# A change to a kernel

A Trainium2 kernel in Tile. Each change is traced through the code before it is run; then its result is given, and at the end why.

## The inputs

The reference program's inputs, by name, type and shape:

~~~text
L0_attn_x: float32 [2, 1024, 512]
L0_attn_Wq: float32 [512, 512]
L0_attn_bq: float32 [512]
L0_attn_Bq: float32 [16, 512]
L0_attn_Aq: float32 [512, 16]
L0_attn_Wk: float32 [512, 512]
L0_attn_bk: float32 [512]
L0_attn_Bk: float32 [16, 512]
L0_attn_Ak: float32 [512, 16]
L0_attn_Wv: float32 [512, 512]
L0_attn_bv: float32 [512]
L0_attn_Bv: float32 [16, 512]
L0_attn_Av: float32 [512, 16]
L0_attn_Wo: float32 [512, 512]
L0_attn_bo: float32 [512]
L0_attn_Bo: float32 [16, 512]
L0_attn_Ao: float32 [512, 16]
L0_ffn_Wg: float32 [512, 8]
L0_ffn_W1: float32 [8, 512, 704]
L0_ffn_W3: float32 [8, 512, 704]
L0_ffn_W2: float32 [8, 704, 512]
L0_ffn_sw1: float32 [512, 704]
L0_ffn_sw3: float32 [512, 704]
L0_ffn_sw2: float32 [704, 512]
~~~

## The kernel

This version passes the check below. Parts that the changes do not touch are left out, as marked.

~~~python
from contextlib import ExitStack
from itertools import cycle
import concourse.bass as bass
import concourse.tile as tile
from concourse import mybir
from concourse.masks import make_identity
from concourse._compat import with_exitstack
F32 = mybir.dt.float32
F32R = mybir.dt.float32r
I32 = mybir.dt.int32
AF = mybir.ActivationFunctionType
ALU = mybir.AluOpType
AX = mybir.AxisListType
PSUM = bass.MemoryType.PSUM
# ... lines 15 to 50 stand in the diff
    def f(ap):
        return ap.bitcast(F32)
    const = ctx.enter_context(tc.tile_pool(name="const", bufs=1, side="left"))
    dram = ctx.enter_context(tc.tile_pool(name="dram", bufs=1, space=DRAM))
    x1p0 = ctx.enter_context(tc.tile_pool(name="x1p0", bufs=1, side="left"))
    x1a = x1p0.tile([P, 8, XW], F32, name="x1a")
    x1p1 = ctx.enter_context(tc.tile_pool(name="x1p1", bufs=1, side="right"))
    x1b = x1p1.tile([P, 8, XW], F32, name="x1b")
    ident = const.tile([P, P], F32, name="ident")
    make_identity(nc, ident)
    ones32 = const.tile([P, 32], F32, name="ones32")
    pool.memset(ones32, 1.0)
    bqk_sb = const.tile([P, 8], F32, name="bqk_sb")
    bo_bc = const.tile([P, D], F32, name="bo_bc")
    att_left = ExitStack()
    stk = att_left.enter_context(tc.tile_pool(name="stk", bufs=1, side="left"))
    mp_ = att_left.enter_context(tc.tile_pool(name="mp_", bufs=2, side="left"))
    att_right = ExitStack()
# ... lines 69 to 80 stand in the diff
            for g in range(NG):
                for hl in range(2):
                    qk_d[w, b, g, hl] = dram.tile([P, L], F32, name=f"qkd{w}{b}{g}{hl}")
    v_d = [dram.tile([L, D], F32, name=f"vd{b}") for b in range(B)]
    def load_k(g):
        kt = Ks[g % 2]
        for blk, hl in ((0, 0), (1, 1), (2, 0)):
            sp.dma_start(
# ... lines 89 to 94 stand in the diff
            sp.dma_start(
                out=f(Qs[u % 3][32 * blk : 32 * blk + 32]),
                in_=qk_d[0, g // NG, g % NG, hl].rearrange("(h p) t -> p h t", p=32)[
# ... lines 98 to 134 stand in the diff
        dve.tensor_tensor(ml, mp[0:16, 0:P], f(mh), ALU.subtract)
        for i, m_ in enumerate((mh, ml)):
            sp.dma_start(
                out=f(Qs[u % 3][96 + i : 97 + i, :, :]).rearrange(
                    "o h (q t) -> o (h q) t", t=P
                ),
                in_=f(m_),
            )
# ... lines 143 to 199 stand in the diff
            act.activation(oh, o, AF.Identity, bias=bias)
            dve.scalar_tensor_tensor(ol, o, bias, f(oh), ALU.add, ALU.subtract)
# ... lines 202 to 208 stand in the diff
                for lhs, rhs in ((hi, wh[2]), (lo, wh[2]), (hi, wl[2])):
                    pe.matmul(o, lhs, rhs[:, k, :], start=n == 0, stop=n == 11)
                    n += 1
                    if n % 6 == 0:
                        pre_s1(tb)
            vv = next(vv_s)
            dve.tensor_tensor(vv, o, bv_bc, ALU.add)
            r0 = (tb % 2) * 512 + t4 * P
            sp.dma_start(out=v_d[tb // 2][r0 : r0 + P, :], in_=vv)
        pre = iter(range(2 * LEAD))
# ... lines 219 to 246 stand in the diff
                load_q(1)
                load_k(1)
                load_q(2)
    po, rt, xts = {}, {}, {}
    NB = T // 256
    def p3(nm, side):
# ... lines 253 to 259 stand in the diff
            po['flx'].tile([P, KC, 256], F32R, name=f"xth{nm}", tag="xth", bufs=XTB),
            po['flx'].tile([P, KC, 256], F32R, name=f"xtl{nm}", tag="xtl", bufs=XTB),
        )
    def xpose(xt, half, row, nm):
        tp = bank(f"tp{nm}_{half}", "tp", 2)
        for k in range(KC):
            pe.transpose(tp[:, k * P : k * P + P], row[:, k * P : k * P + P], ident)
        cs = slice(half * P, half * P + P)
        tv = tp.rearrange("p (k t) -> p k t", k=KC)
        act.copy(xt[0][:, :, cs], tv)
        dve.tensor_tensor(xt[1][:, :, cs], tv, f(xt[0][:, :, cs]), ALU.subtract)
    def router_setup():
        fl = po["fl"]
        wgf = fl.tile([P, KC, E], F32, name="wgf")
        sp.dma_start(out=wgf, in_=wg)
        wgr = fl.tile([P, KC, 2, 2 * E], F32R, name="wgr")
        pool.memset(f(wgr), 0.0)
        act.copy(wgr[:, :, 0, 0:E], wgf)
        dve.tensor_tensor(wgr[:, :, 0, E : 2 * E], wgf, f(wgr[:, :, 0, 0:E]), ALU.subtract)
        act.copy(wgr[:, :, 1, 0:E], wgf)
# ... lines 280 to 294 left out
        tokid = fl.tile([P, NT], I32, name="tokid")
        pool.iota(tokid, pattern=[[P, NT]], base=0, channel_multiplier=1)
        for b in range(B):
            pool.tensor_copy(
                x1[b][:, :, D + 1 : D + 2].bitcast(I32),
# ... lines 300 to 303 left out
        for e in range(E):
            pool.memset(erow[:, :, e : e + 1], float(CAP * e))
            pool.memset(efirst[:, :, e : e + 1], float(E - e))
# ... lines 307 to 309 left out
    def logits_a(blk):
        xt = xts[blk]
        lp = bank(f"lg{blk}", "tp", 2)
        n = 0
        for k in range(KC):
            for q in range(2):
                pe.matmul(
                    lp[0 : 2 * E, 0:256], rt["wgr"][:, k, q, :], xt[q][:, k, :],
                    start=n == 0, stop=n == 7,
                )
                n += 1
        lss[blk] = po["fl"].tile([2 * E, 256], F32, name=f"ls{blk}", tag="ls", bufs=2)
        act.copy(lss[blk], lp[0 : 2 * E, 0:256])
    def logits_b(blk):
        lt = bank(f"lt{blk}", "tp", 2)
        for hf in range(2):
            pe.matmul(
                lt[:, hf * E : hf * E + E], lss[blk][:, hf * P : hf * P + P], rt["fold"],
                start=True, stop=True,
            )
        dve.tensor_copy(
            rt["lg"][:, 2 * blk : 2 * blk + 2, :],
            lt[:, 0 : 2 * E].rearrange("p (t e) -> p t e", e=E),
        )
    def prep_block(blk):
        xts[blk] = new_xt(f"s{blk}")
        for hf in range(2):
            i = blk * 2 + hf
            xpose(xts[blk], hf, x1[i // 8][:, i % 8, 0:D], f"s{blk}")
    wchunk, wraw = {}, {}
    def w13_load(e, c):
        w = 512 if c == 5 else 1024
        if e < 0:
            raw = po["frw"].tile([P, 2, 512], F32, name=f"w13r{c}", tag="w13r", bufs=RB)
        else:
            n = (e * 6 + c) % 7
            raw = x1[n // 4][:, n % 4 * 2 : n % 4 * 2 + 2, 0:D]
        raw = raw[:, : w // 512, :]
        src = s13 if e < 0 else w13[e]
        sp.dma_start(
            out=raw, in_=src[:, c * 1024 : c * 1024 + w].rearrange("p (a b) -> p a b", b=512)
        )
        wraw[e, c] = raw
    def w13_split(e, c):
        raw = wraw[e, c]
# ... lines 355 to 361 stand in the diff
        st = small.tile([P, 6], F32, name=f"st{nm}", tag="lnst", bufs=2)
        mv = small.tile([P, 2], F32, name=f"mv{nm}", tag="lnmv", bufs=2)
        sc = small.tile([P, 4], F32, name=f"sc{nm}", tag="lnsc", bufs=2)
        dve.bn_stats(st, src)
# ... lines 366 to 412 stand in the diff
            if kc == 0:
                avs[u] = avp.tile([P, 512], F32, name=f"av{u}", tag="av")
            for h in range(4):
                pe.matmul(
                    avs[u][32 * h : 32 * h + 32, :],
                    vts[g][:, kc, 32 * h : 32 * h + 32],
                    pts[t, h // 2][:, h % 2, :],
                    start=kc == 0,
                    stop=kc == 7,
                    skip_group_check=True,
                )
            for pr in range(2):
# ... lines 425 to 431 stand in the diff
            avt = ap.tile([P, 512], F32, name=f"avt{u}", tag="avt", bufs=2)
            act.copy(avt, avs[u])
            sm = one.tile([P, 512], F32, name=f"sm{u}", tag="one")
            parts = [lambda h, k_=k_: pts[u * 8 + k_, h // 2][:, h % 2, :] for k_ in DIRECT]
            parts.append(lambda h: accs[u, h // 2][:, h % 2, :])
            for i, pf in enumerate(parts):
                for h in range(4):
                    pe.matmul(
                        sm[32 * h : 32 * h + 32, :],
                        ones32,
                        pf(h),
                        start=i == 0,
# ... lines 444 to 449 stand in the diff
            rd = dram.tile([4, 512], F32, name=f"rd{u}")
            sp.dma_start(out=sd, in_=rc[0:P:32, :])
            r16 = ap.tile([P, 16], F32, name=f"r16_{u}", tag="r16", bufs=1)
            sp.dma_start(out=r16, in_=sd.rearrange("h (j c) -> (h j) c", c=16))
            dve.reciprocal(r16, r16)
            sp.dma_start(out=rd.rearrange("h (j c) -> (h j) c", c=16), in_=r16)
            rc = ap.tile([P, 512], F32, name=f"rb{u}", tag="rb", bufs=1)
            for h in range(4):
                sp.dma_start(
                    out=rc[32 * h : 32 * h + 32, :],
# ... lines 460 to 487 stand in the diff
                lo = at_l[:, k, i * P : i * P + P]
# ... lines 489 to 499 stand in the diff
                if u >= 1 and u + 2 < NU:
# ... lines 501 to 548 stand in the diff
    ps = ctx.enter_context(tc.tile_pool(name="ps3", bufs=1, space=PSUM, reuse_waits="tile"))
    po["ps"] = ps
    fl = po["fl"]
    lg, upper, onesq, erow, efirst = (rt[n] for n in ("lg", "upper", "onesq", "erow", "efirst"))
    slot_i = fl.tile([P, NT], I32, name="slot_i")
    xd_d = dram.tile([T, XW], F32, name="xd_d")
    bs_d = dram.tile([T, D], F32, name="bs_d")
    ctx.enter_context(tc.manual_schedule(engines=MAN3))
    def w2_load(e, c):
        if e < 0:
            raw = fr.tile([P, 512], F32, name=f"w2r{c}", tag="bt", bufs=BTB)
        else:
            raw = fr.tile([P, 512], F32, name=f"w2r{e}_{c}", tag="w2r", bufs=4)
        src = s2 if e < 0 else w2[e]
        sp.dma_start(out=raw, in_=src[:, c * 512 : c * 512 + 512])
        wraw[e, 6 + c] = raw
    def w2_split(e, c):
        raw = wraw[e, 6 + c]
        hl = fr.tile([P, 2, 512], F32R, name=f"w2s{e}_{c}", tag="w2s", bufs=6)
        act.copy(hl[:, 0, :], raw)
        pool.tensor_tensor(hl[:, 1, :], raw, f(hl[:, 0, :]), ALU.subtract)
        wchunk[e, 6 + c] = hl
    def ffn1(e, blk, xt, c):
        hp = bank(f"h{e}_{blk}_{c}", "hp", 3)
        wt = wchunk[e, c]
        nw = 1 if c == 5 else 2
        for j in range(nw):
            n = 0
            for k in range(KC):
                ws = [wt[:, q, (k * nw + j) * P : (k * nw + j) * P + P] for q in range(2)]
                for lhs, rhs in ((ws[0], xt[0]), (ws[0], xt[1]), (ws[1], xt[0])):
                    pe.matmul(
                        hp[:, j * 256 : j * 256 + 256], lhs, rhs[:, k, :],
# ... lines 582 to 584 left out
        hs = fr.tile([P, 2, 256], F32R, name=f"hs{e}_{blk}_{c}", tag="hs", bufs=7)
        sl = fr.tile([P, 256], F32, name=f"sl{e}_{blk}_{c}", tag="sl", bufs=2)
        if c < 5:
            act.activation(sl, hp[:, 0:256], AF.Silu)
            dve.tensor_tensor(sl, hp[:, 256:512], sl, ALU.mult)
            act.copy(hs[:, 0, :], sl)
            dve.tensor_tensor(hs[:, 1, :], sl, f(hs[:, 0, :]), ALU.subtract)
        else:
            act.activation(sl[64:128], hp[0:64, 0:256], AF.Silu)
            dve.tensor_tensor(sl[64:128], hp[64:128, 0:256], sl[64:128], ALU.mult)
            act.copy(hs[0:64, 0, :], sl[64:128])
            act.copy(hs[64:128, 1, :], sl[64:128])
            dve.tensor_tensor(
                hs[64:128, 0, :], sl[64:128], f(hs[64:128, 1, :]), ALU.subtract
            )
        return hs
    def ffn2(e, blk, hss, half):
        o = bank(f"y{e}_{blk}_{half}", "y", 2)
        cs = slice(half * P, half * P + P)
        n = 0
        for c in range(6):
            hs, wt = hss[c], wchunk[e, 6 + c]
            if c < 5:
                mm = (
                    (hs[:, 0, cs], wt[:, 0, :]),
                    (hs[:, 1, cs], wt[:, 0, :]),
                    (hs[:, 0, cs], wt[:, 1, :]),
                )
            else:
                mm = ((hs[:, 0, cs], wt[:, 0, :]), (hs[0:64, 0, cs], wt[0:64, 1, :]))
            for lhs, rhs in mm:
                pe.matmul(o, lhs, rhs, start=n == 0, stop=n == 16)
                n += 1
        return o
    def router():
        def t3(nm):
            return fl.tile([P, NT, E], F32, name=nm, tag="r3", bufs=5)
        def t2(nm):
            return fl.tile([P, NT], F32, name=nm)
        def t1(nm):
            return fl.tile([P, E], F32, name=nm)
# ... lines 626 to 628 left out
        mx, sm, gate = t2("mx"), t2("rsum"), t2("gate")
        dve.tensor_reduce(mx, lg, AX.X, ALU.max)
        ex = t3("ex")
        tt(ex, lg, bc(mx), ALU.subtract)
        act.activation(ex, ex, AF.Exp)
        dve.tensor_reduce(sm, ex, AX.X, ALU.add)
        dve.reciprocal(gate, sm)
        oh, fv = t3("oh"), t2("fv")
        tt(oh, lg, bc(mx), ALU.is_equal)
        tt(oh, oh, efirst, ALU.mult)
        dve.tensor_reduce(fv, oh, AX.X, ALU.max)
        tt(oh, efirst, bc(fv), ALU.is_equal)
        def prefix(dst, src, n, w, nm):
            yield
            pi = bank(f"pi{nm}", "tp", 2)
            pe.matmul(pi[:, : n * w], upper, src, start=True, stop=True)
            pt_ = bank(f"pt{nm}", "tp", 2)
            pe.matmul(pt_[:, : n * w], onesq, src, start=True, stop=True)
            a = fl.tile([P, n, w], F32, name=f"sca{nm}")
            c = fl.tile([P, n, w], F32, name=f"scb{nm}")
            dve.tensor_copy(a, pt_[:, : n * w].rearrange("p (t e) -> p t e", e=w))
            sh = 1
            while sh < n:
                dve.tensor_copy(c[:, :sh, :], a[:, :sh, :])
                tt(c[:, sh:, :], a[:, sh:, :], a[:, : n - sh, :], ALU.add)
# ... lines 654 to 657 left out
            tt(dst[:, 1:, :], piv[:, 1:, :], a[:, : n - 1, :], ALU.add)
            return a
        pos = t3("pos")
        tot = yield from prefix(pos, oh.rearrange("p t e -> p (t e)"), NT, E, "o")
        tt(pos, pos, oh, ALU.mult)
        ps1, keep, flat = t2("ps1"), t2("keep"), t2("flat")
        dve.tensor_reduce(ps1, pos, AX.X, ALU.add)
        dve.tensor_scalar(keep, ps1, float(CAP), None, ALU.is_le)
        tt(oh, oh, erow, ALU.mult)
        dve.tensor_reduce(flat, oh, AX.X, ALU.add)
        tt(flat, flat, ps1, ALU.add)
        for b in range(B):
            tt(
                x1[b][:, :, D : D + 1],
                gate[:, b * 8 : b * 8 + 8].rearrange("p (t o) -> p t o", o=1),
                keep[:, b * 8 : b * 8 + 8].rearrange("p (t o) -> p t o", o=1),
                ALU.mult,
            )
        drop, rank = t2("drop"), t2("rank")
        dve.tensor_scalar(drop, keep, -1.0, 1.0, ALU.mult, ALU.add)
        yield from prefix(
# ... lines 679 to 681 left out
        dve.tensor_scalar(filled, tot[:, NT - 1, :], float(CAP), None, ALU.min)
        ca, cb = t1("ca"), t1("cb")
        dve.memset(ca[:, 0:1], 0.0)
        dve.tensor_scalar(ca[:, 1:], filled[:, : E - 1], -1.0, float(CAP), ALU.mult, ALU.add)
        sh = 1
        while sh < E:
            dve.tensor_copy(cb[:, :sh], ca[:, :sh])
            tt(cb[:, sh:], ca[:, sh:], ca[:, : E - sh], ALU.add)
# ... lines 690 to 696 left out
        tt(
            ge, ge,
            filled.rearrange("p (o e) -> p o e", o=1).to_broadcast([P, NT, E]), ALU.mult,
        )
        ds_ = t2("dslot")
        dve.tensor_reduce(ds_, ge, AX.X, ALU.add)
        tt(ds_, ds_, rank, ALU.add)
        tt(flat, flat, ds_, ALU.subtract)
        tt(flat, flat, keep, ALU.mult)
        tt(flat, flat, ds_, ALU.add)
        dve.tensor_scalar(slot_i, flat, -1.0, None, ALU.add)
        for i in range(NT):
            pool.indirect_dma_start(
                out=xd_d,
                out_offset=bass.IndirectOffsetOnAxis(ap=slot_i[:, i : i + 1], axis=0),
# ... lines 712 to 714 left out
    def shared_out(blk, hss):
        for hf in range(2):
            i = blk * 2 + hf
            o = ffn2(-1, blk, hss, hf)
            bt = fr.tile([P, D], F32, name=f"bt{i}", tag="bt", bufs=BTB)
            dve.tensor_tensor(bt, o, x1[i // 8][:, i % 8, 0:D], ALU.add)
            sp.dma_start(out=bs_d[i * P : i * P + P, :], in_=bt)
    xrows, xte = {}, {}
    meta = fl.tile([P, 2 * E, 2], F32, name="meta")
    def load_rows(e):
        for hf in range(2):
            r0 = e * CAP + hf * P
            xd = fr.tile([P, D], F32, name=f"xd{e}{hf}", tag="xd", bufs=4)
            sp.dma_start(out=xd, in_=xd_d[r0 : r0 + P, 0:D])
            xrows[e, hf] = xd
    def prep_expert(e):
        xte[e] = new_xt(f"e{e}")
        for hf in range(2):
            xpose(xte[e], hf, xrows[e, hf], f"e{e}")
    bases = {}
    def load_base(j):
        bases[j] = fr.tile([P, D], F32, name=f"be{j}", tag="bt", bufs=BTB)
        pool.indirect_dma_start(
            out=bases[j],
            out_offset=None,
            in_=bs_d,
            in_offset=bass.IndirectOffsetOnAxis(ap=meta[:, j, 1:2].bitcast(I32), axis=0),
        )
    def expert_out(e, hss):
        for hf in range(2):
            o = ffn2(e, 0, hss, hf)
            j = 2 * e + hf
            bt = bases[j]
            dve.scalar_tensor_tensor(bt, o, meta[:, j, 0:1], bt, ALU.mult, ALU.add)
            layer_norm(bt, bt, fr, f"e{e}{hf}")
            pool.indirect_dma_start(
                out=out,
                out_offset=bass.IndirectOffsetOnAxis(
                    ap=meta[:, j, 1:2].bitcast(I32), axis=0
                ),
                in_=bt,
                in_offset=None,
            )
# ... lines 758 to 773 stand in the diff
        e = -1 if shared else st - NB
        nxt = e + 1 if st >= NB - 1 else None
        xt = xts[st] if shared else xte[e]
        hss = []
        for c in range(6):
            hss.append(ffn1(e, st if shared else 0, xt, c))
            if c == 1 and pend:
                pend()
            for fn, a_ in sched.get((st, c), ()):
                fn(a_)
            n = (st - NB + 1) * 6 + c
            if 0 <= n + AHEAD < E * 6:
                w13_load(*divmod(n + AHEAD, 6))
            if nxt is not None and nxt < E:
                if c == 0 and nxt + 1 < E:
                    load_rows(nxt + 1)
                if c == 3:
                    prep_expert(nxt)
                w13_split(nxt, c)
# ... lines 793 to 799 left out
        if st == NB - 3:
            sp.dma_start(out=meta, in_=xd_d[:, D : D + 2].rearrange("(j p) c -> p j c", p=P))
# ... lines 802 to 804 left out
        if shared:
            pend = lambda st=st, hss=hss: shared_out(st, hss)
        else:
            pend = lambda e=e, hss=hss: expert_out(e, hss)
    pend()
def kernel(**inputs):
    import numpy as np
    import concourse.bacc as bacc
    from concourse.bass_utils import run_bass_kernel_spmd
    g = lambda n: np.asarray(inputs[n])
    a = lambda n: g("L0_attn_" + n)
    m = lambda n: g("L0_ffn_" + n)
    def pack13(w1, w3):
        w1 = w1.reshape(KC, P, H).transpose(1, 0, 2)
        w3 = w3.reshape(KC, P, H).transpose(1, 0, 2)
        cs = []
        for c in range(6):
            s = slice(c * P, min(c * P + P, H))
            cs.append(np.concatenate([w1[:, :, s], w3[:, :, s]], axis=2).reshape(P, -1))
        return np.concatenate(cs, axis=1)
    def pack2(w):
# ... lines 826 to 831 stand in the diff
        "x": x,
# ... lines 833 to 840 stand in the diff
        "s13": pack13(m("sw1"), m("sw3")),
        "s2": pack2(m("sw2")),
    }
    nc = bacc.Bacc("TRN2", target_bir_lowering=False, num_devices=1)
    feeds, args = {}, []
    for n, v in arrays.items():
        v = np.ascontiguousarray(v)
        feeds[f"in_{n}_dram"] = v
        args.append(
            nc.dram_tensor(
                f"in_{n}_dram", v.shape, mybir.dt.from_np(v.dtype), kind="ExternalInput"
            ).ap()
        )
    o = nc.dram_tensor("out_0_dram", (T, D), F32, kind="ExternalOutput").ap()
    with tile.TileContext(nc) as tc:
        kernel_body(tc, *args, o)
    r = run_bass_kernel_spmd(nc, [feeds], core_ids=[0])
    return r.results[0]["out_0_dram"].reshape(B, L, D)
~~~

## The check

Each version is built for the chip and then run in the instruction-level simulator with its race detector on. The run must end, and the outputs must be finite and agree with the reference within bounds. A version can fail by a data race, a semaphore race, a deadlock, NaN or inf, wrong values, a read of memory that it has not written, or a refusal by the build. The simulator fills memory that was never written with NaN and refuses most reads of bytes that still belong to an earlier tile. Tile gives a tile its slot at its first write; tiles of one tag take their slots in the order in which the code first writes them, while other ready work may be reordered; a deadlock over slots is found when the kernel is built.

## Change 1, to the kernel above

~~~diff
--- before.py
+++ after.py
@@ -15,36 +15,51 @@
 DRAM = bass.MemoryType.DRAM
 P = 128
 B, L, D = 2, 1024, 512
+NU = 16
 T = B * L
 NH, HD = 16, 32
 NG = 4
 KC = D // P
 R = 16
+LR = 64 + R
 LORA = 0.5
 SCALE = HD ** -0.5
 E, CAP, H = 8, 256, 704
 EPS = 1e-5
-RSEED = 0x5F3759DF - 0x400000 + 0x40000000
+RSEED = 0x5F3759DF - (1 << 22) - (1 << 30)
 NT = T // P
-LEAD = 11
+LEAD = 12
 PTB = 11
 MAN1 = {mybir.EngineType.PE}
 MAN3 = {mybir.EngineType.PE}
-DIRECT = (3, 7)
-FIN = 1
-NRM = 7
+DIRECT = (7,)
+FIN = 2
+NRM = 6, 7
 XTB = 5
+ON_DVE = ((1, 0), (1, 1))
+OPROJ_AT = (64, 66, 68, 70, 73, 75, 77, 79)
 RB = 2
 BTB = 4
 AHEAD = 5
 W2_AT = {2: (0, 1), 3: (2,), 4: (3,), 5: (4, 5)}
-MPJ, MPP = 0, 3
+MPJ, MPP = 0, 1
+RDIR = NU - 2
+FINE, NRME = 1, 3
+DVE_END = tuple((i, j) for i in range(1, 7) for j in range(2))
+OPROJ1 = -4
+TAIL = "n s0 s1 s2 p0 o4 o5 s3 p1 o6 s4 o7 a0 s5".split()
+SCHED = {
+    (0, 1): "p2", (0, 2): "a1", (0, 3): "b0", (0, 4): "p3", (0, 5): "b1",
+    (1, 0): "a2 p4", (1, 1): "a3", (1, 2): "b2 a4", (1, 3): "b3 p5", (1, 4): "b4",
+    (1, 5): "a5 p6", (2, 1): "b5 a6", (2, 3): "b6", (2, 5): "p7",
+    (3, 1): "a7", (3, 2): "b7", (3, 3): "r0", (3, 5): "r1", (4, 1): "r2",
+}
 W13 = 5 * 1024 + 512
 W2W = 6 * 512
 XW = D + 2
 @with_exitstack
 def kernel_body(
-    ctx, tc, xT, x, wT, bqk, bvo, lB, lAT, wg, w13, w2, s13, s2, out
+    ctx, tc, xT, x, wT, bqk, bvo, lora, wg, w13, w2, s13, s2, out
 ):
     nc = tc.nc
     pe, act, dve, pool, sp = nc.tensor, nc.scalar, nc.vector, nc.gpsimd, nc.sync
@@ -69,12 +84,12 @@
     wop = att_right.enter_context(tc.tile_pool(name="wop", bufs=1, side="right"))
     one_ps = ExitStack()
     one = one_ps.enter_context(tc.tile_pool(name="one", bufs=3, space=PSUM))
+    avp = one_ps.enter_context(tc.tile_pool(name="avp", bufs=1, space=PSUM))
+    s1p = one_ps.enter_context(tc.tile_pool(name="s1p", bufs=2, space=PSUM))
     wo_h = wop.tile([P, KC, D], F32R, name="wo_h")
     wo_l = wop.tile([P, KC, D], F32R, name="wo_l")
     Ks = [stk.tile([98, 4, 1024], F32R, name=f"ks{i}") for i in range(2)]
     Qs = [stk.tile([98, 4, 512], F32R, name=f"qs{i}") for i in range(3)]
-    for k_ in Ks:
-        pool.memset(f(k_[96:98, :, :]), -1.0)
     qk_d = {}
     for w in range(2):
         for b in range(B):
@@ -89,6 +104,17 @@
                 out=f(kt[32 * blk : 32 * blk + 32]),
                 in_=qk_d[1, g // NG, g % NG, hl].rearrange("(h p) t -> p h t", p=32),
             )
+    def load_v(g):
+        if g < NG:
+            vts[g] = x1b[:, :, g * P : g * P + P]
+        else:
+            vts[g] = mp_.tile([P, 8, P], F32, name=f"vt{g}", tag="vt", bufs=2)
+        sp.dma_start(
+            out=vts[g],
+            in_=v_d[g // NG].rearrange("(c p) d -> p c d", p=P)[
+                :, :, (g % NG) * P : (g % NG) * P + P
+            ],
+        )
     def load_q(u):
         g, qb = u // 2, u % 2
         for blk, hl in ((0, 0), (1, 0), (2, 1)):
@@ -98,37 +124,33 @@
                     :, :, qb * 512 : qb * 512 + 512
                 ],
             )
-    NU = B * NG * 2
     mts, pts, avs, accs, vts = {}, {}, {}, {}, {}
     def s1_step(s, part=None):
         u, j = s // 8, s % 8
         g = u // 2
         if j == 0 and part in (None, 0):
-            mts[u] = mp_.tile([P, 32], F32, name=f"mt{u}", tag="mt", bufs=2)
+            mts[u] = mp_.tile([P, 16], F32, name=f"mt{u}", tag="mt", bufs=2)
         h = j // 2
-        for qt in (2 * (j % 2), 2 * (j % 2) + 1):
+        for half in range(2):
+            if part not in (None, half):
+                continue
+            qt = 2 * (j % 2) + half
+            s1 = s1p.tile([P, 2, 512], F32, name=f"s1_{u}_{h}_{qt}", tag="s1")
             for kh in range(2):
-                if part not in (None, 2 * (qt % 2) + kh):
-                    continue
-                s1 = one.tile([P, 512], F32, name=f"s1_{u}_{h}_{qt}_{kh}", tag="one")
                 pe.matmul(
-                    s1,
+                    s1[:, kh, :],
                     Qs[u % 3][0:96, h, qt * P : qt * P + P],
                     Ks[g % 2][0:96, h, kh * 512 : kh * 512 + 512],
                     start=True,
                     stop=True,
                 )
-                c = (h * 4 + qt) * 2 + kh
-                dve.tensor_reduce(mts[u][:, c : c + 1], s1, AX.X, ALU.max)
+            c = h * 4 + qt
+            dve.tensor_reduce(mts[u][:, c : c + 1], s1, AX.XY, ALU.max)
         if j == MPJ and part in (None, MPP) and u:
             finish_max(u - 1)
     def finish_max(u):
-        m2 = mp_.tile([P, 16], F32, name=f"m2_{u}", tag="m2", bufs=2)
-        dve.tensor_reduce(
-            m2, mts[u].rearrange("p (a b) -> p a b", b=2), AX.X, ALU.max
-        )
         mp = one.tile([P, 512], F32, name=f"mp{u}", tag="one")
-        pe.transpose(mp[0:16, 0:P], m2, ident)
+        pe.transpose(mp[0:16, 0:P], mts[u], ident)
         mh = mp_.tile([16, P], F32R, name=f"mh{u}", tag="mh", bufs=2)
         ml = mp_.tile([16, P], F32R, name=f"ml{u}", tag="ml", bufs=2)
         act.copy(mh, mp[0:16, 0:P])
@@ -143,57 +165,83 @@
     with ExitStack() as ph1, tc.manual_schedule(engines=MAN1):
         wp = ph1.enter_context(tc.tile_pool(name="wp", bufs=1, side="right"))
         sg = ph1.enter_context(tc.tile_pool(name="sg", bufs=2, side="right"))
-        ps = ph1.enter_context(tc.tile_pool(name="ps1", bufs=5, space=PSUM))
+        turn = cycle(range(4))
+        def bank1(nm):
+            if next(turn) == 3:
+                return avp.tile([P, 512], F32, name=nm, tag="av")
+            return one.tile([P, 512], F32, name=nm, tag="one")
         wraw_s = cycle([x1b[:, i, 0:D] for i in range(8)])
+        lraw_s = cycle([x1a[:, i, 0:D] for i in range(4, 8)])
         xraw_s = cycle([x1a[:, i, 0:D] for i in range(4)])
-        vv_s = cycle([x1a[:, i, 0:D] for i in range(4, 8)])
-        lB_sb = wp.tile([R, 4, D], F32, name="lB_sb")
-        lA_sb = wp.tile([R, 4, D], F32, name="lA_sb")
-        sp.dma_start(out=lB_sb, in_=lB)
-        sp.dma_start(out=lA_sb, in_=lAT)
+        vv_s = cycle([x1a[:, i, 0:D] for i in range(4, 6)])
         wh = [wp.tile([P, KC, D], F32R, name=f"wh{i}") for i in range(3)] + [wo_h]
         wl = [wp.tile([P, KC, D], F32R, name=f"wl{i}") for i in range(3)] + [wo_l]
         bv_bc = wp.tile([P, D], F32, name="bv_bc")
-        def load_w(i):
+        def load_w(i, also=lambda k: None):
             raws = []
+            for j in range(2):
+                raw = next(lraw_s)[0:LR]
+                sp.dma_start(out=raw, in_=lora[i, j])
+                raws.append(raw)
             for k in range(KC):
                 raw = next(wraw_s)
                 sp.dma_start(out=raw, in_=wT[i, k])
                 raws.append(raw)
+                also(k)
             return raws
         def prep_w(i, raws):
+            for k, lp in enumerate(fold_w(i, raws)):
+                split_w(i, k, raws, lp)
+        def fold_w(i, raws):
+            ba = []
+            for j, lo in ((0, 64), (1, 32)):
+                t_ = sg.tile([LR, D], F32R, name=f"lora{i}{j}", tag=f"lora{j}", bufs=1)
+                act.copy(t_, raws[j])
+                rows = slice(lo, lo + R)
+                dve.tensor_tensor(t_[rows], raws[j][rows], f(t_[rows]), ALU.subtract)
+                ba.append(t_)
+            lps = []
             for k in range(KC):
-                lp = ps.tile([P, D], F32, name=f"lp{i}{k}", tag="ps")
-                pe.matmul(
-                    lp, lB_sb[:, i, k * P : k * P + P], lA_sb[:, i, :], start=True, stop=True
-                )
-                dve.scalar_tensor_tensor(raws[k], lp, LORA, raws[k], ALU.mult, ALU.add)
-                act.copy(wh[i][:, k, :], raws[k])
-                dve.tensor_tensor(wl[i][:, k, :], raws[k], f(wh[i][:, k, :]), ALU.subtract)
+                if k % 2 == 0:
+                    two = s1p.tile([P, 2, 512], F32, name=f"lp{i}{k}", tag="s1")
+                lp = two[:, k % 2, :]
+                pe.matmul(lp, ba[0][:, k * P : k * P + P], ba[1], start=True, stop=True)
+                lps.append(lp)
+            return lps
+        def split_w(i, k, raws, lp):
+            raw = raws[2 + k]
+            dve.scalar_tensor_tensor(raw, lp, LORA, raw, ALU.mult, ALU.add)
+            act.copy(wh[i][:, k, :], raw)
+            dve.tensor_tensor(wl[i][:, k, :], raw, f(wh[i][:, k, :]), ALU.subtract)
+        def load_xk(tb, k):
+            raw = next(xraw_s)
+            sp.dma_start(out=raw, in_=xT[tb, k])
+            return raw
+        def split_xk(tb, k, raw):
+            hi = sg.tile([P, 512], F32R, name=f"xh{tb}{k}", tag="xh", bufs=6)
+            lo = sg.tile([P, 512], F32R, name=f"xl{tb}{k}", tag="xl", bufs=6)
+            act.copy(hi, raw)
+            (pool if tb == 0 else dve).tensor_tensor(lo, raw, f(hi), ALU.subtract)
+            return hi, lo
         def load_x(tb):
-            res = []
+            return [load_xk(tb, k) for k in range(KC)]
+        def split_x(tb, raws):
+            return [split_xk(tb, k, raw) for k, raw in enumerate(raws)]
+        def proj_k(o, xs, w, g, k):
+            hi, lo = xs[k]
+            a = wh[w][:, k, g * P : g * P + P]
+            c = wl[w][:, k, g * P : g * P + P]
+            for i, (lhs, rhs) in enumerate(((a, hi), (a, lo), (c, hi))):
+                pe.matmul(o, lhs, rhs, start=k + i == 0, stop=k + i == KC + 1)
+        def proj_qk(tb, xs, w, g):
+            o = bank1(f"o{tb}{w}{g}")
             for k in range(KC):
-                raw = next(xraw_s)
-                sp.dma_start(out=raw, in_=xT[tb, k])
-                hi = sg.tile([P, 512], F32R, name=f"xh{tb}{k}", tag="xh", bufs=6)
-                lo = sg.tile([P, 512], F32R, name=f"xl{tb}{k}", tag="xl", bufs=6)
-                act.copy(hi, raw)
-                dve.tensor_tensor(lo, raw, f(hi), ALU.subtract)
-                res.append((hi, lo))
-            return res
-        def proj_qk(tb, xs, w, g):
+                proj_k(o, xs, w, g, k)
+                if k % 2:
+                    pre_s1(tb)
+            store_qk(tb, w, g, o)
+        def store_qk(tb, w, g, o):
             b, c0 = tb // 2, (tb % 2) * 512
-            o = ps.tile([P, 512], F32, name=f"o{tb}{w}{g}", tag="ps")
-            n = 0
-            for k in range(KC):
-                hi, lo = xs[k]
-                a = wh[w][:, k, g * P : g * P + P]
-                c = wl[w][:, k, g * P : g * P + P]
-                for lhs, rhs in ((a, hi), (a, lo), (c, hi)):
-                    pe.matmul(o, lhs, rhs, start=n == 0, stop=n == 11)
-                    n += 1
-                    if n % 6 == 0:
-                        pre_s1(tb)
             bias = bqk_sb[:, w * 4 + g : w * 4 + g + 1]
             oh = sg.tile([P, 512], F32R, name=f"oh{tb}{w}{g}", tag="oh")
             ol = sg.tile([P, 512], F32R, name=f"ol{tb}{w}{g}", tag="ol")
@@ -202,7 +250,7 @@
             sp.dma_start(out=qk_d[w, b, g, 0][:, c0 : c0 + 512], in_=f(oh))
             sp.dma_start(out=qk_d[w, b, g, 1][:, c0 : c0 + 512], in_=f(ol))
         def proj_v(tb, xs, t4):
-            o = ps.tile([P, 512], F32, name=f"v{tb}{t4}", tag="ps")
+            o = bank1(f"v{tb}{t4}")
             n = 0
             for k in range(KC):
                 hi, lo = (z[:, t4 * P : t4 * P + P] for z in xs[k])
@@ -219,28 +267,52 @@
         def pre_s1(tb):
             if tb == 3:
                 for i in pre:
-                    for part in (2 * (i % 2), 2 * (i % 2) + 1):
-                        s1_step(i // 2, part)
+                    s1_step(i // 2, i % 2)
                     break
-        r0 = load_w(0)
+        x0 = []
+        r0 = load_w(0, lambda k: x0.append(load_xk(0, k)))
+        r1 = load_w(1)
         sp.dma_start(out=bqk_sb, in_=bqk)
-        prep_w(0, r0)
-        xs = load_x(0)
-        prep_w(1, load_w(1))
+        lps = fold_w(0, r0)
+        os_ = [bank1(f"o00{g}") for g in range(NG)]
+        xs = []
+        for k in range(KC):
+            split_w(0, k, r0, lps[k])
+            xs.append(split_xk(0, k, x0[k]))
+            for g in range(NG):
+                proj_k(os_[g], xs, 0, g, k)
+            if k == KC - 3:
+                prep_w(1, r1)
+        for k_ in Ks:
+            pool.memset(f(k_[96:98, :, :]), -1.0)
         for tb in range(4):
-            for g in range(NG):
-                for w in range(2):
-                    proj_qk(tb, xs, w, g)
             if tb == 0:
-                sp.dma_start(out=bv_bc, in_=bvo[0:1, :].partition_broadcast(P))
-                sp.dma_start(out=bo_bc, in_=bvo[1:2, :].partition_broadcast(P))
-                prep_w(2, load_w(2))
+                for g in range(NG):
+                    store_qk(0, 0, g, os_[g])
+                    if g == 1:
+                        sp.dma_start(out=bv_bc, in_=bvo[0:1, :].partition_broadcast(P))
+                        r2 = load_w(2)
+                for g in range(NG):
+                    proj_qk(tb, xs, 1, g)
+                    if g == 1:
+                        prep_w(2, r2)
+            else:
+                for g in range(NG):
+                    for w in range(2):
+                        proj_qk(tb, xs, w, g)
+            if tb < 3:
+                xr = load_x(tb + 1)
             for t4 in range(4):
                 proj_v(tb, xs, t4)
+                if t4 == 1 and tb < 3:
+                    xn = split_x(tb + 1, xr)
             if tb == 0:
+                sp.dma_start(out=bo_bc, in_=bvo[1:2, :].partition_broadcast(P))
                 prep_w(3, load_w(3))
-            if tb < 3:
-                xs = load_x(tb + 1)
+            xs = xn
+            if tb == 2:
+                for g in range(NG):
+                    load_v(g)
             if tb == 1:
                 load_k(0)
                 load_q(0)
@@ -253,7 +325,7 @@
         return ctx.enter_context(tc.tile_pool(name=nm, bufs=1, side=side, reuse_waits="tile"))
     def bank(nm, tag, bufs):
         if po["ps"] is one:
-            tag, bufs = "one", 3
+            return one.tile([P, 512], F32, name=nm, tag="one")
         return po["ps"].tile([P, 512], F32, name=nm, tag=tag, bufs=bufs)
     def new_xt(nm):
         return (
@@ -355,7 +427,7 @@
         hl = po["frw"].tile([P, 2, 2, 512], F32R, name=f"w13s{e}_{c}", tag="w13s", bufs=6)
         hi, lo = (hl[:, q, : raw.shape[1], :] for q in range(2))
         act.copy(hi, raw)
-        dve.tensor_tensor(lo, raw, f(hi), ALU.subtract)
+        (pool if e < 0 else dve).tensor_tensor(lo, raw, f(hi), ALU.subtract)
         wchunk[e, c] = hl.rearrange("p q a b -> p q (a b)")
     x1 = (x1a, x1b)
     def layer_norm(dst, src, small, nm):
@@ -366,47 +438,40 @@
         dve.bn_aggr(mv, st)
         hv, rs, q = (sc[:, i : i + 1] for i in range(3))
         dve.tensor_scalar(hv, mv[:, 1:2], -0.5, -0.5 * EPS, ALU.mult, ALU.add)
-        dve.tensor_scalar(q.bitcast(I32), hv.bitcast(I32), 1, None, ALU.logical_shift_right)
         dve.tensor_scalar(
-            rs.bitcast(I32), q.bitcast(I32), -1.0, float(RSEED), ALU.mult, ALU.add
+            rs.bitcast(I32), hv.bitcast(I32), -0.5, float(RSEED), ALU.mult, ALU.add
         )
         for _ in range(3):
             dve.scalar_tensor_tensor(q, rs, hv, rs, ALU.mult, ALU.mult)
             dve.scalar_tensor_tensor(rs, q, 1.5, rs, ALU.add, ALU.mult)
         dve.tensor_scalar(dst, src, mv[:, 0:1], rs, ALU.subtract, ALU.mult)
     ph2 = ExitStack()
-    with ph2, tc.manual_schedule(engines={mybir.EngineType.PE}):
+    with ph2, tc.manual_schedule(engines={mybir.EngineType.PE,mybir.EngineType.DVE,mybir.EngineType.Activation,mybir.EngineType.Pool,mybir.EngineType.SP}):
         ptp = att_left.enter_context(
             tc.tile_pool(name="ptp", bufs=PTB, side="left", reuse_waits="tile")
         )
         ap = ph2.enter_context(
             tc.tile_pool(name="ap", bufs=1, side="right", reuse_waits="tile")
         )
-        big = ph2.enter_context(tc.tile_pool(name="big", bufs=2, space=PSUM, reuse_waits="tile"))
-        avp = ph2.enter_context(tc.tile_pool(name="avp", bufs=1, space=PSUM, reuse_waits="tile"))
         at_h = ap.tile([P, NG, L], F32R, name="at_h")
         at_l = ap.tile([P, NG, L], F32R, name="at_l")
-        def st_step(t):
+        def st_step(t, between):
             u, kc = t // 8, t % 8
             g = u // 2
-            for pr in range(2):
-                sb = big.tile([P, 2, 512], F32, name=f"st{t}_{pr}", tag="st")
-                for j in range(2):
-                    h = pr * 2 + j
-                    pe.matmul(
-                        sb[:, j, :],
-                        Ks[g % 2][:, h, kc * P : kc * P + P],
-                        Qs[u % 3][:, h, :],
-                        start=True,
-                        stop=True,
-                    )
-                pt = ptp.tile([P, 2, 512], F32, name=f"pt{t}_{pr}", tag="pt")
-                act.activation(pt, sb, AF.Exp, scale=SCALE)
-                pts[t, pr] = pt
-                if t + LEAD < NS:
-                    s1_step(t + LEAD, pr)
-                elif t + LEAD == NS and pr:
-                    finish_max(NU - 1)
+            for h in range(4):
+                sb = one.tile([P, 512], F32, name=f"st{t}_{h}", tag="one")
+                pe.matmul(
+                    sb,
+                    Ks[g % 2][:, h, kc * P : kc * P + P],
+                    Qs[u % 3][:, h, :],
+                    start=True,
+                    stop=True,
+                )
+                if h % 2 == 0:
+                    pts[t, h // 2] = ptp.tile([P, 2, 512], F32, name=f"pt{t}_{h}", tag="pt")
+                act.activation(pts[t, h // 2][:, h % 2, :], sb, AF.Exp, scale=SCALE)
+                for fn in between[h]:
+                    fn()
         def av_step(t):
             u, kc = t // 8, t % 8
             g = u // 2
@@ -425,7 +490,7 @@
                 if kc == 0:
                     accs[u, pr] = pts[t, pr]
                 elif kc not in DIRECT:
-                    eng = dve if u == NU - 1 else pool
+                    eng = dve if (kc, pr) in (DVE_END if u == NU - 1 else ON_DVE) else pool
                     eng.tensor_tensor(accs[u, pr], accs[u, pr], pts[t, pr], ALU.add)
         fin = {}
         def finish(u):
@@ -444,6 +509,11 @@
                         stop=i == len(parts) - 1,
                         skip_group_check=True,
                     )
+            if u >= RDIR:
+                rc = ap.tile([P, 512], F32, name=f"rc{u}", tag="rc", bufs=1)
+                dve.reciprocal(rc, sm)
+                fin[u] = (avt, rc)
+                return
             rc = ap.tile([P, 512], F32, name=f"rc{u}", tag="rc", bufs=1)
             act.copy(rc, sm)
             sd = dram.tile([4, 512], F32, name=f"sd{u}")
@@ -460,28 +530,25 @@
                     in_=rd[h : h + 1, :].partition_broadcast(32),
                 )
             fin[u] = (avt, rc)
-        def normalize(u):
+        def normalize(u, parts=(0, 1)):
             g, qb = u // 2, u % 2
             avt, rc = fin[u]
-            dve.tensor_tensor(avt, avt, rc, ALU.mult)
             cs = slice(qb * 512, qb * 512 + 512)
-            act.copy(at_h[:, g % NG, cs], avt)
-            dve.tensor_tensor(at_l[:, g % NG, cs], avt, f(at_h[:, g % NG, cs]), ALU.subtract)
-        def load_v(g):
-            vts[g] = ap.tile([P, 8, P], F32, name=f"vt{g}", tag="vt", bufs=2)
-            sp.dma_start(
-                out=vts[g],
-                in_=v_d[g // NG].rearrange("(c p) d -> p c d", p=P)[
-                    :, :, (g % NG) * P : (g % NG) * P + P
-                ],
-            )
+            if 0 in parts:
+                dve.tensor_tensor(avt, avt, rc, ALU.mult)
+                act.copy(at_h[:, g % NG, cs], avt)
+            if 1 in parts:
+                dve.tensor_tensor(at_l[:, g % NG, cs], avt, f(at_h[:, g % NG, cs]), ALU.subtract)
         def load_res(b):
             for i in range(8):
                 r0 = b * L + i * P
                 sp.dma_start(out=x1[b][:, i, 0:D], in_=x[r0 : r0 + P, :])
                 pool.tensor_tensor(x1[b][:, i, 0:D], x1[b][:, i, 0:D], bo_bc, ALU.add)
-        def oproj(b, i):
-            o = one.tile([P, 512], F32, name=f"op{b}{i}", tag="one")
+        def oproj(b, i, per=12):
+            if b:
+                o = s1p.tile([P, 2, 512], F32, name=f"op{b}{i}", tag="s1")[:, 0, :]
+            else:
+                o = one.tile([P, 512], F32, name=f"op{b}{i}", tag="one")
             n = 0
             for k in range(KC):
                 hi = at_h[:, k, i * P : i * P + P]
@@ -489,11 +556,16 @@
                 for lhs, rhs in ((hi, wo_h), (lo, wo_h), (hi, wo_l)):
                     pe.matmul(o, lhs, rhs[:, k, :], start=n == 0, stop=n == 11)
                     n += 1
+                    if n % per == 0 and n < 12:
+                        yield
             row = x1[b][:, i, 0:D]
             dve.tensor_tensor(row, o, row, ALU.add)
             layer_norm(row, row, ap, f"a{b}{i}")
+        def run(gen):
+            for _ in gen:
+                pass
         NS = NU * 8
-        load_v(0)
+        op10 = oproj(1, 0, 3)
         for t in range(NS):
             u, k = t // 8, t % 8
             if k == 0:
@@ -501,48 +573,48 @@
                     load_q(u + 2)
                 if u % 2 == 0 and 2 <= u and u // 2 + 1 < B * NG:
                     load_k(u // 2 + 1)
-                if u % 2 == 0 and u // 2 + 1 < B * NG:
+                if u % 2 == 0 and NG <= u // 2 + 1 < B * NG:
                     load_v(u // 2 + 1)
                 if u % 8 == 5:
                     load_res(u // 8)
-            st_step(t)
+            between = [[], [], [], []]
             if t + LEAD < NS:
-                s1_step(t + LEAD, 2)
+                between[0].append(lambda: s1_step(t + LEAD, 0))
+                between[2].append(lambda: s1_step(t + LEAD, 1))
+            elif t + LEAD == NS:
+                between[0].append(lambda: finish_max(NU - 1))
             if t:
-                av_step(t - 1)
-            if t + LEAD < NS:
-                s1_step(t + LEAD, 3)
-            if k == FIN and u:
+                between[1].append(lambda: av_step(t - 1))
+            st_step(t, between)
+            if k == (FINE if u == NU - 1 else FIN) and u:
                 finish(u - 1)
-            if k == NRM and u:
-                normalize(u - 1)
-            if u in (9, 10) and k < 4:
-                oproj(0, (u - 9) * 4 + k)
+            if u == NU - 1:
+                if k == NRME:
+                    normalize(u - 1)
+            elif u:
+                for p in range(2):
+                    if k == NRM[p]:
+                        normalize(u - 1, (p,))
+            if t in OPROJ_AT:
+                run(oproj(0, OPROJ_AT.index(t)))
+            if t - NS >= OPROJ1:
+                next(op10, None)
         av_step(NS - 1)
-        for i in range(4):
-            oproj(1, i)
         finish(NU - 1)
+        run(op10)
+        for i in range(1, 4):
+            run(oproj(1, i))
         att_left.close()
         po.update(frw=p3("frw", "left"), flx=p3("flx", "left"), fl=p3("fl", "left"), ps=one)
         router_setup()
         for c in range(6):
             w13_load(-1, c)
-        for c in range(2):
-            w13_split(-1, c)
-        for blk in range(4):
-            prep_block(blk)
-            if blk:
-                logits_a(blk - 1)
-                if blk > 1:
-                    logits_b(blk - 2)
-        normalize(NU - 1)
-        for i in range(4, 8):
-            w13_split(-1, i - 2)
-            oproj(1, i)
-            if i == 4:
-                logits_a(3)
-                logits_b(2)
-        logits_b(3)
+        for op in TAIL:
+            if op[0] == "n":
+                normalize(NU - 1)
+            else:
+                {"s": lambda c: w13_split(-1, c), "p": prep_block, "a": logits_a,
+                 "b": logits_b, "o": lambda i: run(oproj(1, i))}[op[0]](int(op[1]))
     att_right.close()
     one_ps.close()
     fr = p3("fr", "right")
@@ -758,16 +830,11 @@
     for c in range(6):
         w2_load(-1, c)
         w2_split(-1, c)
-    sched = {
-        (0, 1): [(prep_block, 4)],
-        (0, 3): [(logits_a, 4)], (0, 4): [(logits_b, 4)],
-        (1, 1): [(prep_block, 5)], (1, 3): [(logits_a, 5)], (1, 4): [(logits_b, 5)],
-        (2, 1): [(prep_block, 6)], (2, 3): [(logits_a, 6)], (2, 4): [(logits_b, 6)],
-        (3, 1): [(prep_block, 7)], (3, 3): [(logits_a, 7)], (3, 4): [(logits_b, 7)],
-    }
+    stage = {"p": prep_block, "a": logits_a, "b": logits_b, "r": lambda _: next(rout, None)}
     rout = router()
-    for key in ((3, 4), (4, 0), (4, 3)):
-        sched.setdefault(key, []).append((lambda _: next(rout, None), 0))
+    sched = {}
+    for at, ops in SCHED.items():
+        sched[at] = [(stage[op[0]], int(op[1])) for op in ops.split()]
     pend = None
     for st in range(NB + E):
         shared = st < NB
@@ -826,6 +893,12 @@
         cs = [w[c * P : c * P + P] for c in range(5)]
         cs.append(np.concatenate([w[640:], w[640:]], axis=0))
         return np.concatenate(cs, axis=1)
+    def rows3(*ms):
+        z = np.zeros((len(ms), LR, D), np.float32)
+        for j, w in enumerate(ms):
+            for r in (0, 32, 64):
+                z[j, r : r + R] = w
+        return z
     x = a("x").reshape(T, D)
     arrays = {
         "xT": x.reshape(4, 512, KC, P).transpose(0, 2, 3, 1),
@@ -833,8 +906,7 @@
         "wT": np.stack([a("W" + n).T.reshape(KC, P, D) for n in "qkvo"]),
         "bqk": np.concatenate([a("b" + n).reshape(4, P).T for n in "qk"], axis=1),
         "bvo": np.stack([a("bv"), a("bo")]),
-        "lB": np.stack([a("B" + n) for n in "qkvo"], axis=1),
-        "lAT": np.stack([a("A" + n).T for n in "qkvo"], axis=1),
+        "lora": np.stack([rows3(a("B" + n), a("A" + n).T) for n in "qkvo"]),
         "wg": m("Wg").reshape(KC, P, E).transpose(1, 0, 2),
         "w13": np.stack([pack13(m("W1")[e], m("W3")[e]) for e in range(E)]),
         "w2": np.stack([pack2(m("W2")[e]) for e in range(E)]),
~~~

### Trace

1. The diff in order.
- Constants: LEAD 12, DIRECT (7,), FIN 1 to 2, NRM (6, 7), MPP 1, new RSEED, TAIL and SCHED.
- PSUM pools: `one` (3 slots), `avp` (1) and `s1p` (2 slots of [P,2,512]). `ps1` and `big` go.
- `load_v` moves to x1b columns for g<4 and to `mp_` tag `vt` for the rest.
- `s1_step` uses two-bank tiles and one AX.XY max; `m2` goes.
- Phase 1: `bank1`, the packed `lora` operand, `fold_w`/`split_w`, weight and x loads reordered.
- The subtraction of the shared weights' `w13_split` and that of the first x split move to pool; the layer-norm seed is folded.
- Phase 2: `manual_schedule` now names PE, DVE, Activation, Pool and SP. `st_step` takes `between`; `finish`, `normalize` and `oproj` are re-timed.
- Tail order, `sched` and the host arrays change.

2. PSUM sum. `one` is 3 banks, `avp` 1, and `s1p` has 2 slots of 4 KiB, 4 banks. The total is 8, against 8 banks of 2 KiB per partition. Each matmul output, such as `s1[:, kh, :]`, is at most 512 fp32, within one bank. It fits exactly.

3. LoRA fold. K is LR=80. In `ba[0]` rows 64..79 hold the low part of B; in `ba[1]` rows 32..47 hold the low part of A. The products are hi·hi (rows 0..15), hi·lo (32..47) and lo·hi (64..79); the gaps are zeros from `rows3`. LORA is still applied in `split_w`. The algebra holds.

4. Does `fold_w(1)` stall in phase 1? `fold_w(0)` fills both `s1` slots (k=0,1 and k=2,3). `prep_w(1)` runs after k=1, and its second tile needs the slot read by `split_w(0,2)` and `split_w(0,3)`, written later in the code. Here the manual set is MAN1, PE only. Those DVE reads need only matmuls already issued and loaded raws, so DVE can run them while PE waits. The stall ends.

5. `split_x(tb+1)` at t4==1 asks for four `xh` slots out of 6 while four are live. The third waits for `proj_v` t4=3 on PE, which needs nothing from the blocked ACT copy. Closed.

6. Maxima. `c = h*4 + qt` covers 0..15 over j=0..7 and both halves. `finish_max(u-1)` runs at j=0, part 1 of the next unit, after all 16 columns. `pre_s1` is called 8·2 + 4·2 = 24 times at tb=3, which equals 2·LEAD.

7. Seed. For negative hv with magnitude bits m, the int32 is m−2^31. Times −0.5 this is 2^30−m/2; adding RSEED with its −2^30 gives the old value, 0x5F3759DF−2^22−m/2. Equal up to rounding.

8. `load_v(0..3)` overwrites x1b columns 0..511 after tb=2's projections; v_d[0] comes from tb 0 and 1, and the weight raws have been consumed by then. `load_res(1)` comes at u=13, after units 0..7 used those columns. Sound.

9. Phase 2 with five manual engines. Each named engine now keeps code order, so only a slot wait that points forward in the code can close a cycle. Tag `vt`: at t=80 `load_v(6)` on SP waits for the last read of vt4, in `av_step(79)` within the same t. PE reaches that read without any later SP instruction. No cycle.

10. Tag `one`: each `st` tile is read by the `act.activation` that follows it, `mp` by the copies after its transpose, and `sm` by the next `act.copy` or `reciprocal`. Tag `s1` is read by the following `tensor_reduce`, or in `oproj(1, i)` by the following `tensor_tensor`. None points forward.

11. Tag `av` has one slot (`bufs=1`). The first write of `avs[u]` is in `av_step(8u)` at kc=0, called from `between[1].append(lambda: av_step(t - 1))` at t=8u+1. The last read of `avs[u-1]` is `act.copy(avt, avs[u-1])` in `finish(u-1)`, called after `st_step(t, between)` when k==FIN=2, that is t=8u+2. The slot wait points forward. Does another line release it sooner?

12. First trip, u=1. At t=8, `av_step(7)` finishes `avs[0]`. At t=9, PE issues st9 h=0, `s1_step(21, 0)`, st9 h=1, then the first matmul of `av_step(8)`, which needs the slot of `avs[0]`. That slot is freed only by the ACT copy in `finish(0)`, at t=10. In ACT's code order, ahead of that copy, stand the exps of st9 h=2 and h=3 and of st10 h=0..3. The exp of st9 h=2 reads a matmul which PE issues only after `av_step(8)`, since `between[1]` runs inside the h loop at h=1.

13. So PE waits for ACT's copy, ACT's copy is behind exp(st9, h=2), and that exp waits for PE behind `av_step(8)`. Before the change the same inversion stood (finish at k=1 after `av_step`), but only PE was manual: ACT could take the copy early, since `avs[0]` was already complete. With `Activation` in the set that escape is gone.

14. A middle trip, u=8: the write is at t=65 and the copy at t=66, the same cycle. The last, u=15, has FINE=1: write at t=121, copy after st121; the exps of st121 h=2,3 still precede the copy. FIN back at 1 would not open the loop either.

15. Remaining places. `oproj(0, i)` for i≥4 starts at t=73, after `normalize(7)` at t=70,71. `op10` starts at t=124, after `normalize(14)` at t=123. In the tail, six `w13_load` over RB=2 stall SP in turn until `s0`, `s1`, `s2` and `s3`, on ACT and Pool, which need no later SP work. SCHED's `p5` at (1,3) takes the slot of block 0, done by then.

16. Forecast: one fault, certain on every schedule that keeps ACT and PE in code order: the single `av` slot closes a wait cycle at t=9 between `av_step(8)` and `finish(0)`'s copy. It is a cycle over a slot, so the build should already find it. The values traced in the other hunks appear correct. The remaining doubt is whether the manual set on ACT is as strict as on PE.

Verdict before the run: it deadlocks (chance of passing: 5 in 100).

### Result

The version deadlocked.

~~~text
DeadlockException: Deadlock detected!
Tile av1_1608 (needed by I-1609, InstMatmult from kernel.py::481) is waiting for a slot of tag 'av' of pool 'avp' (bufs=1); all of that tag's slots are held by av0_1375.
If the tiles on a line above must be live at the same time, raise bufs= for their tag or give some of them another tag.
  line 927, in kernel: with tile.TileContext(nc) as tc:
~~~

## Trying a fix

Steps 12 and 13 found this: `av1`, needed by I-1609 (line 481), waits for tag `av` (bufs=1), held by `av0`, whose copy in `finish(0)` is fixed behind later exps. The `manual_schedule` line set it off. PE alone must be named, so that ACT may take that ready copy early; the new timings stay.

~~~diff
--- before.py
+++ after.py
@@ -447,5 +447,5 @@
         dve.tensor_scalar(dst, src, mv[:, 0:1], rs, ALU.subtract, ALU.mult)
     ph2 = ExitStack()
-    with ph2, tc.manual_schedule(engines={mybir.EngineType.PE,mybir.EngineType.DVE,mybir.EngineType.Activation,mybir.EngineType.Pool,mybir.EngineType.SP}):
+    with ph2, tc.manual_schedule(engines={mybir.EngineType.PE}):
         ptp = att_left.enter_context(
             tc.tile_pool(name="ptp", bufs=PTB, side="left", reuse_waits="tile")
~~~

While PE waits at `av_step(8)`, the copy of `avs[0]` depends only on finished matmuls and a free `avt` slot, so ACT can take it before the exp of st9 h=2. The same holds at each later unit. Other tags keep their counts: `pt` peaks at 10 of 11 slots and PSUM stays at 8 banks. The remaining risk is a wrong value or race in another hunk that the build deadlock hid; the trace found none. Chance of passing: 92 in 100.

The patched version passed the check.

The run confirms that naming PE alone ends the deadlock; the patched version was not run on a chip. The patch cures the fault and gives up the fixed code order that the change laid on DVE, ACT, Pool and SP. That PE alone must be named goes too far: the traced cycle needs only PE and ACT in code order. A set without `Activation` but with DVE, Pool and SP was not tried. Another place to mend, untested, is to copy `avs[u]` right after the `kc == 7` matmuls of `av_step`. The other hunks passed together, so none is proven alone.

## Why change 1 failed

The rule comes from the code and the message: a tag with one slot, two engines in fixed order, and a release that stands in ACT's order behind exps whose matmuls PE issues only after the write that needs the slot. Before the change `finish` also came after `av_step`, but `st_step(t)` stood whole before `av_step(t - 1)`, and `finish` followed in the same t. Every exp ahead of the copy then had its matmul ahead of the waiting write. The change put `av_step` between the heads of `st_step` and moved `finish` to k=2, and fixed ACT's order; the new placing and the fixed order together close the cycle.

On a chip. The build stops while the instructions are being ordered, so no program exists and nothing reaches a chip.

The trace in hindsight. Steps 11 and 12 and the first sentence of step 13 decided it: the single `av` slot, the write at t=9, the copy at t=10, and the exp of st9 h=2 ahead of that copy in ACT order. Step 13 is wrong that the same inversion stood before the change: the release did come later in the code than the write, but no exp that depended on PE's later work stood ahead of it, so this wait did not need ACT's freedom to reorder. Recounting gives the same values: 8 PSUM banks, 24 calls of `pre_s1` at tb=3, t=65 and 66 for u=8, and t=121 for u=15.

Step 16 left open whether the set binds ACT as strictly as PE. The deadlock, and the pass of the patched version with PE alone in the set, support that it does, though the patch freed four engines at once and so does not single out ACT. Step 14's remark on FIN back at 1 was not run. The trace forecast no second fault, and none showed in the patched version; that pass does not test the other slot waits under five manual engines.

To carry over. When engines are added to a manual schedule, check each tag whose slots are reused: the last use that frees a slot, if its engine is in the set, must not stand, in its engine's code order, behind work that needs the next first write to that slot, or that needs anything queued behind that write on its own manual engine.
